# A change to a kernel

A Trainium2 kernel in raw Bass. Each change is traced through the code before it is run; then its result is given, and at the end why.

## The inputs

From the reference program:

~~~python
kernel_name = 'mk_conv_seq_d1_conv_nchw128_aab832'
_drawn_inputs = setup_inputs
def setup_inputs(seed: int = 0):
    np.random.seed(seed)
    _w = jnp.asarray
    def _rec_inputs():
        import jax
        import jax.numpy as jnp
        _gk = jax.random.key(seed)
        x = -0.0002928 + 1 * jax.random.normal(jax.random.fold_in(_gk, 1), (8, 128, 64, 64), jnp.float32)
        return x
    x = _rec_inputs()
    def _L0_conv_setup():
        import math
        import jax, jax.numpy as jnp
        import numpy as np
        def _unfold(x, kh, kw, dh, dw, ph, pw):
            n, c, h, w = x.shape
            xp = jnp.pad(x, ((0, 0), (0, 0), (ph, ph), (pw, pw)))
            patches = jnp.stack([xp[:, :, i * dh:i * dh + h, j * dw:j * dw + w] for i in range(kh) for j in range(kw)], axis=2)
            return patches
        key = jax.random.key(seed)
        k1, k2, k3, k4 = jax.random.split(key, 4)
        n, c, h, w = (8, 128, 64, 64)
        x = jax.random.normal(k1, (n, c, h, w), dtype=jnp.float32)
        p1_w = 0.1 * jax.random.normal(k2, (1, c, h, 1), dtype=jnp.float32)
        p7_w = jax.random.normal(k3, (c, c), dtype=jnp.float32) / np.sqrt(c)
        p10_w = jax.random.normal(k4, (c * 21, c // 4), dtype=jnp.float32) / np.sqrt(c // 4)
        return {'x': x, 'p1_w': p1_w, 'p7_w': p7_w, 'p10_w': p10_w}
    _L0_conv_all = _L0_conv_setup()
    _L0_conv_in = {k: v for k, v in _L0_conv_all.items() if k in ('p1_w', 'p7_w', 'p10_w', )}
    del _L0_conv_all
    return {
        "x": x,
        "L0_conv_p1_w": _L0_conv_in["p1_w"],
        "L0_conv_p7_w": _L0_conv_in["p7_w"],
        "L0_conv_p10_w": _L0_conv_in["p10_w"],
    }
def setup_inputs(seed=0):
    import zlib
    import numpy as np
    out = dict(_drawn_inputs(seed))
    spreads = {}
    factors = {}
    for name, (base, spread) in spreads.items():
        noise = np.random.default_rng([zlib.crc32(name.encode()), seed]).standard_normal(out[name].shape)
        drawn = base * np.exp(spread * noise) if base else spread * noise
        out[name] = jnp.asarray(drawn.astype(out[name].dtype))
    for name, factor in factors.items():
        out[name] = (out[name] * factor).astype(out[name].dtype)
    return out
~~~

## The kernel

This version passes the check below.

~~~python
from contextlib import ExitStack
import concourse.bass as bass
from concourse import mybir
P = 128
N_IMG, C, H, W = 8, 128, 64, 64
GROUPS = 4
CG = C // GROUPS
KH, KW = 3, 7
TAPS = KH * KW
PIX = H * W
HALF = 512
QUARTER = 2 * HALF
ROWS_F = 16
PHASES = 4
BLOCKS = 16
BLOCKS_PAD = 18
PAIRS = 32
TILE = 64
WCOLS = 4 * TILE
SETS = 3
RB_W = W + 12
PS_W = W + 6
LO = 6
SCALE = 1.0 / ((H * W) ** 0.5 * (C * TAPS) ** 0.5)
FIFTH = -1.0 / 5.0
LAST = N_IMG - 1
UNITS = N_IMG * GROUPS
SMALL = 16 * 3
WARM = 3
F32 = mybir.dt.float32
ALU = mybir.AluOpType
ACT = mybir.ActivationFunctionType
U_0, U_2, U_3, U_1 = range(4)
V_0, V_2, V_1, V_3 = range(4)
def conv_seq_kernel(nc, x_nat, x_pix, x_conv, p1, p1T, p7T, w_tiles, out):
    with ExitStack() as ctx:
        def sb(name, shape):
            return ctx.enter_context(nc.sbuf_tensor(name, shape, F32))
        def bank(name):
            return ctx.enter_context(nc.psum_tensor(name, [P, HALF], F32))
        def sem(name):
            return ctx.enter_context(nc.semaphore(name))
        u_planes = sb("u_planes", [P, GROUPS, 4, WCOLS])
        u_sum = sb("u_sum", [P, GROUPS, WCOLS])
        xw = sb("xw", [P, 3, 2, BLOCKS_PAD, PAIRS + 1])
        v_planes = sb("v_planes", [P, 3, 4, BLOCKS_PAD, PAIRS])
        q_sb = sb("q_sb", [P, HALF])
        xn = sb("xn", [P, 4, QUARTER])
        relu_pad = sb("relu_pad", [P, 2, ROWS_F, RB_W])
        pair_sum = sb("pair_sum", [P, ROWS_F, PS_W])
        box = sb("box", [P, 4, QUARTER])
        base = sb("base", [P, 8, HALF])
        t2 = sb("t2", [P, 8, HALF])
        t1T = sb("t1T", [P, 2, BLOCKS, C])
        yT = sb("yT", [P, 2, BLOCKS, C])
        p1T_sb = sb("p1T_sb", [P, 2, C])
        p1_sb = sb("p1_sb", [P, H])
        p1_plus = sb("p1_plus", [P, H])
        p7_sb = sb("p7_sb", [P, P])
        p7_fifth = sb("p7_fifth", [P, P])
        a_part = sb("a_part", [P, P])
        aT = sb("aT", [P, 2, P])
        ps_y = [[bank(f"ps_y{s}{e}") for e in range(2)] for s in range(SETS)]
        ps_p7 = bank("ps_p7")
        ps_t13 = bank("ps_t13")
        tail_p7 = {3: ps_y[2][0], 4: ps_y[2][1], 6: ps_t13, 7: ps_y[0][1]}
        tail_t13 = [ps_y[0][0], ps_y[2][0], ps_y[2][1], ps_y[1][0], ps_y[1][1], ps_p7, ps_t13, ps_y[0][1]]
        def p7_bank(n, h):
            if n == 0 and h in (1, 3):
                return ps_t13
            return tail_p7.get(h, ps_p7) if n == LAST else ps_p7
        def t13_bank(n, h):
            if n == LAST:
                return tail_t13[h]
            return ps_y[0][0] if (n, h) == (LAST - 1, 7) else ps_t13
        def a_banks(n):
            return ps_y[(GROUPS * (n + 1) + 2) % SETS]
        w_loaded = [sem(f"w_loaded{g}") for g in range(GROUPS)]
        small_loaded = sem("small_loaded")
        xw_loaded = [sem(f"xw_loaded{b}") for b in range(3)]
        xn_loaded = [sem(f"xn_loaded{f}") for f in range(4)]
        xp_loaded = [sem(f"xp_loaded{q}") for q in range(4)]
        zeroed = sem("zeroed")
        p1_plus_ready = sem("p1_plus_ready")
        p7_scaled = sem("p7_scaled")
        p7_bank_set = sem("p7_bank_set")
        u_steps = sem("u_steps")
        u_later = sem("u_later")
        v_ready = sem("v_ready")
        early_ready = sem("early_ready")
        pq_half = sem("pq_half")
        pq_done = sem("pq_done")
        q_copied = sem("q_copied")
        seeded = sem("seeded")
        m_half = sem("m_half")
        m_done = sem("m_done")
        y_turned = sem("y_turned")
        t1_ready = sem("t1_ready")
        a_done = sem("a_done")
        a_part_ready = sem("a_part_ready")
        aT_ready = sem("aT_ready")
        relu_ready = sem("relu_ready")
        box_steps = sem("box_steps")
        x_seeded = sem("x_seeded")
        item_half = sem("item_half")
        p7_done = sem("p7_done")
        base_ready = sem("base_ready")
        t2_ready = sem("t2_ready")
        t13_done = sem("t13_done")
        out_ready = sem("out_ready")
        stored = [sem(f"stored{h}") for h in range(8)]
        U_STEPS = 3
        BOX_STEPS = 3
        def wait(eng, s, value):
            if value > 0:
                eng.wait_ge(s, value)
        block = ctx.enter_context(nc.Block())
        @block.sync
        def _(sp):
            def load_weights(g):
                sp.dma_start(u_planes[:, g, 0:3, :], w_tiles[g]).then_inc(w_loaded[g], 16)
            def load_group(u):
                if u >= UNITS:
                    return
                wait(sp, v_ready, 3 * (u - 3) + 3)
                sp.dma_start(xw[:, u % 3], x_conv[u // GROUPS, u % GROUPS]).then_inc(xw_loaded[u % 3], 16)
            def load_natural(n, f):
                wait(sp, t2_ready, 8 * (n - 1) + 2 * f + 2)
                wait(sp, base_ready, 8 * (n - 1) + 2 * f + 2)
                sp.dma_start(xn[:, f, :], x_nat[n, :, f, :]).then_inc(xn_loaded[f], 16)
            def load_pixels(n, parts_from=0, parts_to=4):
                wait(sp, a_done, n)
                for q in range(parts_from, parts_to):
                    e, j = q // 2, 8 * (q % 2)
                    sp.dma_start(t1T[:, e, j:j + 8, :], x_pix[n, :, e, j:j + 8, :]).then_inc(xp_loaded[q], 16)
            def store(n, h):
                if n < 0:
                    return
                sp.wait_ge(out_ready, 8 * n + h + 1)
                sp.dma_start(out[n, :, h * HALF:(h + 1) * HALF], base[:, h, :]).then_inc(stored[h], 16)
            load_group(0)
            load_weights(0)
            load_group(1)
            load_weights(1)
            load_weights(2)
            load_group(2)
            load_weights(3)
            sp.dma_start(p1_sb[:], p1).then_inc(small_loaded, 16)
            sp.dma_start(p7_sb[:], p7T).then_inc(small_loaded, 16)
            sp.dma_start(p1T_sb[:], p1T).then_inc(small_loaded, 16)
            load_natural(0, 0)
            load_pixels(0, 0, 2)
            load_group(3)
            load_pixels(0, 2, 4)
            load_natural(0, 1)
            load_group(4)
            load_natural(0, 2)
            load_group(5)
            load_natural(0, 3)
            load_group(6)
            for n in range(1, N_IMG):
                u = GROUPS * n
                load_group(u + 3)
                load_natural(n, 0)
                store(n - 2, 5)
                store(n - 2, 6)
                load_natural(n, 1)
                load_group(u + 4)
                store(n - 2, 7)
                load_pixels(n)
                load_natural(n, 2)
                store(n - 1, 0)
                load_group(u + 5)
                store(n - 1, 1)
                store(n - 1, 2)
                load_natural(n, 3)
                load_group(u + 6)
                store(n - 1, 3)
                store(n - 1, 4)
            for h in range(5, 8):
                store(LAST - 1, h)
            for h in range(8):
                store(LAST, h)
            for h in range(8):
                sp.wait_ge(stored[h], 16 * N_IMG)
        @block.gpsimd
        def _(pool):
            def t1_part(n, q):
                e, j = q // 4, 4 * (q % 4)
                pool.wait_ge(xp_loaded[q // 2], 16 * (n + 1))
                part = t1T[:, e, j:j + 4, :]
                nc.gpsimd.tensor_tensor(part, part, p1T_sb[:, e, :].unsqueeze(1).broadcast_to([P, 4, C]),
                                        ALU.mult).then_inc(t1_ready, 1)
            def weights(g):
                pool.wait_ge(w_loaded[g], 16)
                nc.gpsimd.tensor_tensor(u_sum[:, g, :], u_planes[:, g, U_0, :], u_planes[:, g, U_3, :],
                                        ALU.add).then_inc(u_later, 1)
                pool.wait_ge(u_later, U_STEPS * (g - 2) + 1)
                nc.gpsimd.tensor_tensor(u_planes[:, g, U_1, :], u_sum[:, g, :], u_planes[:, g, U_2, :],
                                        ALU.add).then_inc(u_later, 1)
                pool.wait_ge(u_later, U_STEPS * (g - 2) + 2)
                nc.gpsimd.tensor_tensor(u_planes[:, g, U_2, :], u_sum[:, g, :], u_planes[:, g, U_2, :],
                                        ALU.subtract).then_inc(u_later, 1)
            pool.wait_ge(v_ready, 6)
            weights(2)
            pool.wait_ge(v_ready, 9)
            weights(3)
            pool.wait_ge(small_loaded, SMALL)
            nc.gpsimd.tensor_scalar_add(p1_plus[:], p1_sb[:], 1.0).then_inc(p1_plus_ready, 1)
            for q in range(8):
                pool.wait_ge(v_ready, 9 + 3 * (q // 2))
                t1_part(0, q)
            for n in range(1, N_IMG):
                pool.wait_ge(box_steps, BOX_STEPS * (4 * n + 1) + (2 if n > 1 else 0))
                for q in range(3):
                    t1_part(n, q)
                pool.wait_ge(box_steps, BOX_STEPS * (4 * n + 2) + (1 if n > 1 else 0))
                for q in range(3, 6):
                    t1_part(n, q)
                pool.wait_ge(box_steps, BOX_STEPS * (4 * n + 2) + 3)
                for q in range(6, 8):
                    t1_part(n, q)
        @block.scalar
        def _(act):
            def copy(dst, src, scale=1.0):
                return nc.scalar.activation(dst, src, ACT.Copy, scale=scale)
            def copy_two(u):
                act.wait_ge(pq_done, u + 1)
                wait(act, seeded, 2 * u)
                copy(q_sb[:], ps_y[u % SETS][1][:], 0.5).then_inc(q_copied, 1)
            def relu(n, f):
                if n < 0:
                    return
                i = 4 * n + f
                act.wait_ge(xn_loaded[f], 16 * (n + 1))
                wait(act, box_steps, BOX_STEPS * (i - 1))
                nc.scalar.activation(relu_pad[:, i % 2, :, LO:LO + W],
                                     xn[:, f, :].rearrange("p (a b) -> p a b", b=W),
                                     ACT.Relu).then_inc(relu_ready, 1)
            def seed_x(n, h):
                if n < 0:
                    return
                i = 8 * n + h
                act.wait_ge(xn_loaded[h // 2], 16 * (n + 1))
                act.wait_ge(p7_bank_set, WARM)
                if n == 0 and h < 5:
                    wait(act, base_ready, h - 1)
                elif n < LAST or h < 3:
                    act.wait_ge(base_ready, i)
                elif h < 5:
                    act.wait_ge(y_turned, 2 * (UNITS - 2))
                elif h == 5:
                    act.wait_ge(base_ready, 8 * n + 3)
                elif h == 6:
                    act.wait_ge(out_ready, 8 * n - 1)
                else:
                    act.wait_ge(y_turned, 2 * (UNITS - 1))
                copy(p7_bank(n, h)[:], xn[:, h // 2, (h % 2) * HALF:(h % 2 + 1) * HALF]).then_inc(x_seeded, 1)
            def base_half(n, h):
                if n < 0:
                    return
                act.wait_ge(p7_done, 8 * n + h + 1)
                wait(act, stored[h], 16 * n)
                copy(base[:, h, :], p7_bank(n, h)[:]).then_inc(base_ready, 1)
            def t2_half(n, h):
                if n < 0:
                    return
                f = h // 2
                act.wait_ge(xn_loaded[f], 16 * (n + 1))
                act.wait_ge(p1_plus_ready, 1)
                wait(act, t13_done, 8 * (n - 1) + h + 1)
                for r in range(8):
                    at = (h % 2) * HALF + W * r
                    last = nc.scalar.activation(t2[:, h, W * r:W * (r + 1)], xn[:, f, at:at + W], ACT.Copy,
                                                scale=p1_plus[:, 8 * h + r:8 * h + r + 1])
                last.then_inc(t2_ready, 1)
            def first_part_of_a(n):
                if n < 0:
                    return
                act.wait_ge(a_done, n + 1)
                wait(act, aT_ready, n)
                copy(a_part[:], a_banks(n)[0][:, 0:P], SCALE).then_inc(a_part_ready, 1)
            copy_two(0)
            copy_two(1)
            act.wait_ge(small_loaded, SMALL)
            copy(p7_fifth[:], p7_sb[:], FIFTH).then_inc(p7_scaled, 1)
            relu(0, 0)
            seed_x(0, 0)
            seed_x(0, 1)
            copy_two(2)
            relu(0, 1)
            t2_half(0, 0)
            copy_two(3)
            relu(0, 2)
            t2_half(0, 1)
            for n in range(1, N_IMG):
                u = GROUPS * n
                if n == 1:
                    base_half(0, 0)
                    seed_x(0, 2)
                    base_half(0, 1)
                    seed_x(0, 3)
                    copy_two(4)
                    relu(0, 3)
                    t2_half(0, 2)
                    base_half(0, 2)
                    seed_x(0, 4)
                    base_half(0, 3)
                    t2_half(0, 3)
                    relu(1, 0)
                    first_part_of_a(0)
                    base_half(0, 4)
                    seed_x(0, 5)
                    base_half(0, 5)
                    seed_x(0, 6)
                    copy_two(5)
                    t2_half(0, 4)
                    t2_half(0, 5)
                else:
                    relu(n - 1, 3)
                    base_half(n - 1, 2)
                    seed_x(n - 1, 3)
                    t2_half(n - 1, 2)
                    base_half(n - 1, 3)
                    seed_x(n - 1, 4)
                    copy_two(u)
                    t2_half(n - 1, 3)
                    relu(n, 0)
                    base_half(n - 1, 4)
                    seed_x(n - 1, 5)
                    t2_half(n - 1, 4)
                    first_part_of_a(n - 1)
                    base_half(n - 1, 5)
                    seed_x(n - 1, 6)
                    copy_two(u + 1)
                    t2_half(n - 1, 5)
                relu(n, 1)
                base_half(n - 1, 6)
                seed_x(n - 1, 7)
                t2_half(n - 1, 6)
                base_half(n - 1, 7)
                seed_x(n, 0)
                copy_two(u + 2)
                t2_half(n - 1, 7)
                relu(n, 2)
                base_half(n, 0)
                seed_x(n, 1)
                t2_half(n, 0)
                base_half(n, 1)
                seed_x(n, 2)
                copy_two(u + 3)
                t2_half(n, 1)
            seed_x(LAST, 3)
            seed_x(LAST, 4)
            relu(LAST, 3)
            t2_half(LAST, 2)
            base_half(LAST, 2)
            seed_x(LAST, 5)
            base_half(LAST, 3)
            t2_half(LAST, 3)
            seed_x(LAST, 6)
            seed_x(LAST, 7)
            t2_half(LAST, 4)
            base_half(LAST, 4)
            for h in range(5, 8):
                t2_half(LAST, h)
            base_half(LAST, 5)
            base_half(LAST, 6)
            first_part_of_a(LAST)
            base_half(LAST, 7)
        @block.vector
        def _(dve):
            def weights(g):
                dve.wait_ge(w_loaded[g], 16)
                nc.vector.tensor_tensor(u_sum[:, g, :], u_planes[:, g, U_0, :], u_planes[:, g, U_3, :],
                                        ALU.add).then_inc(u_steps, 1)
                dve.wait_ge(u_steps, U_STEPS * g + 1)
                nc.vector.tensor_tensor(u_planes[:, g, U_1, :], u_sum[:, g, :], u_planes[:, g, U_2, :],
                                        ALU.add).then_inc(u_steps, 1)
                dve.wait_ge(u_steps, U_STEPS * g + 2)
                nc.vector.tensor_tensor(u_planes[:, g, U_2, :], u_sum[:, g, :], u_planes[:, g, U_2, :],
                                        ALU.subtract).then_inc(u_steps, 1)
            def early_planes(u):
                planes_load(u)
                if u == 0:
                    nc.vector.tensor_tensor(v_planes[:, u, V_2], xw[:, u, 1, :, 0:PAIRS], xw[:, u, 0, :, 1:PAIRS + 1],
                                            ALU.subtract).then_inc(early_ready, 1)
                else:
                    second = xw[:, u, 0, :, 1:PAIRS + 1].unsqueeze(1).broadcast_to([P, 2, BLOCKS_PAD, PAIRS])
                    nc.vector.tensor_tensor(v_planes[:, u, V_0:V_2 + 1], xw[:, u, :, :, 0:PAIRS], second,
                                            ALU.subtract).then_inc(early_ready, 1)
                nc.vector.tensor_tensor(v_planes[:, u, V_1], xw[:, u, 1, :, 0:PAIRS], xw[:, u, 0, :, 1:PAIRS + 1],
                                        ALU.add).then_inc(early_ready, 1)
            def early_planes_rest():
                nc.vector.tensor_tensor(v_planes[:, 0, V_0], xw[:, 0, 0, :, 0:PAIRS], xw[:, 0, 0, :, 1:PAIRS + 1],
                                        ALU.subtract).then_inc(v_ready, 1)
                for u in range(2):
                    nc.vector.tensor_tensor(v_planes[:, u, V_3], xw[:, u, 1, :, 1:PAIRS + 1], xw[:, u, 1, :, 0:PAIRS],
                                            ALU.subtract).then_inc(v_ready, 2 + u)
            def planes_load(u):
                dve.wait_ge(xw_loaded[u % 3], 16 * (u // 3 + 1))
                wait(dve, m_done, u - 2)
            def planes_low(u):
                if u >= UNITS:
                    return
                b = u % 3
                planes_load(u)
                second = xw[:, b, 0, :, 1:PAIRS + 1].unsqueeze(1).broadcast_to([P, 2, BLOCKS_PAD, PAIRS])
                nc.vector.tensor_tensor(v_planes[:, b, V_0:V_2 + 1], xw[:, b, :, :, 0:PAIRS], second,
                                        ALU.subtract).then_inc(v_ready, 1)
            def planes_high(u):
                if u >= UNITS:
                    return
                b = u % 3
                nc.vector.tensor_tensor(v_planes[:, b, V_1], xw[:, b, 1, :, 0:PAIRS], xw[:, b, 0, :, 1:PAIRS + 1],
                                        ALU.add).then_inc(v_ready, 1)
                nc.vector.tensor_tensor(v_planes[:, b, V_3], xw[:, b, 1, :, 1:PAIRS + 1], xw[:, b, 1, :, 0:PAIRS],
                                        ALU.subtract).then_inc(v_ready, 1)
            def seeds(u):
                one, two = ps_y[u % SETS]
                dve.wait_ge(pq_done, u + 1)
                dve.wait_ge(q_copied, u + 1)
                nc.vector.scalar_tensor_tensor(out=two[:], in0=one[:], scalar=0.5, in1=q_sb[:], op0=ALU.mult,
                                               op1=ALU.add).then_inc(seeded, 1)
                dve.wait_ge(seeded, 2 * u + 1)
                nc.vector.scalar_tensor_tensor(out=one[:], in0=one[:], scalar=0.5, in1=q_sb[:], op0=ALU.mult,
                                               op1=ALU.subtract).then_inc(seeded, 1)
            def turn_y(u):
                if u < 0:
                    return
                n, g = u // GROUPS, u % GROUPS
                dve.wait_ge(m_done, u + 1)
                wait(dve, a_done, n)
                for e in range(2):
                    nc.vector.transpose(yT[:, e, :, CG * g:CG * (g + 1)], ps_y[u % SETS][e][:].rearrange(
                        "p (j r) -> p j r", r=PAIRS)).then_inc(y_turned, 1)
            def box_pairs(n, f):
                if n < 0:
                    return
                i = 4 * n + f
                dve.wait_ge(relu_ready, i + 1)
                wait(dve, box_steps, BOX_STEPS * (i - 1) + 2)
                r = relu_pad[:, i % 2]
                nc.vector.tensor_tensor(pair_sum[:], r[:, :, 0:PS_W], r[:, :, 3:3 + PS_W],
                                        ALU.add).then_inc(box_steps, 1)
            def box_fours(n, f):
                if n < 0:
                    return
                dve.wait_ge(box_steps, BOX_STEPS * (4 * n + f) + 1)
                wait(dve, p7_done, 8 * (n - 1) + 2 * f + 2)
                nc.vector.tensor_tensor(box[:, f, :].rearrange("p (a b) -> p a b", b=W), pair_sum[:, :, 0:W],
                                        pair_sum[:, :, 6:6 + W], ALU.add).then_inc(box_steps, 1)
            def box_last(n, f):
                if n < 0:
                    return
                i = 4 * n + f
                dst = box[:, f, :].rearrange("p (a b) -> p a b", b=W)
                dve.wait_ge(box_steps, BOX_STEPS * i + 2)
                nc.vector.tensor_tensor(dst, dst, relu_pad[:, i % 2, :, 12:12 + W], ALU.add).then_inc(box_steps, 1)
            def second_part_of_a(n):
                if n < 0:
                    return
                dve.wait_ge(a_done, n + 1)
                dve.wait_ge(a_part_ready, n + 1)
                wait(dve, t13_done, 8 * (n - 1))
                nc.vector.scalar_tensor_tensor(out=aT[:, n % 2, :], in0=a_banks(n)[1][:, 0:P], scalar=SCALE,
                                               in1=a_part[:], op0=ALU.mult, op1=ALU.add).then_inc(aT_ready, 1)
            def max_half(n, h):
                if n < 0:
                    return
                dve.wait_ge(t13_done, 8 * n + h + 1)
                dve.wait_ge(base_ready, 8 * n + h + 1)
                nc.vector.tensor_tensor(base[:, h, :], t13_bank(n, h)[:], base[:, h, :],
                                        ALU.max).then_inc(out_ready, 1)
            def box_sums(n, f):
                box_pairs(n, f)
                box_fours(n, f)
                box_last(n, f)
            nc.vector.memset(relu_pad[:, 1], 0.0).then_inc(zeroed, 1)
            nc.vector.memset(relu_pad[:, 0], 0.0).then_inc(zeroed, 1)
            early_planes(0)
            weights(0)
            early_planes(1)
            weights(1)
            early_planes_rest()
            seeds(0)
            planes_low(2)
            planes_high(2)
            seeds(1)
            turn_y(0)
            box_pairs(0, 0)
            planes_low(3)
            planes_high(3)
            seeds(2)
            box_fours(0, 0)
            turn_y(1)
            box_last(0, 0)
            planes_low(4)
            planes_high(4)
            seeds(3)
            turn_y(2)
            box_sums(0, 1)
            for n in range(1, N_IMG):
                u = GROUPS * n
                if n > 1:
                    turn_y(u - 2)
                planes_low(u + 1)
                max_half(n - 2, 5)
                planes_high(u + 1)
                if n == 2:
                    box_pairs(1, 2)
                if n > 1:
                    box_fours(n - 1, 2)
                    box_last(n - 1, 2)
                max_half(n - 2, 6)
                seeds(u)
                turn_y(u - 1)
                if n == 1:
                    box_sums(0, 2)
                planes_low(u + 2)
                max_half(n - 2, 7)
                planes_high(u + 2)
                if n == 1:
                    box_pairs(0, 3)
                    second_part_of_a(0)
                    box_fours(0, 3)
                    box_last(0, 3)
                    box_pairs(1, 0)
                else:
                    box_sums(n - 1, 3)
                    second_part_of_a(n - 1)
                    box_sums(n, 0)
                max_half(n - 1, 0)
                seeds(u + 1)
                turn_y(u)
                planes_low(u + 3)
                max_half(n - 1, 1)
                planes_high(u + 3)
                if n == 1:
                    box_fours(1, 0)
                    box_last(1, 0)
                else:
                    box_pairs(n, 1)
                    box_fours(n, 1)
                max_half(n - 1, 2)
                seeds(u + 2)
                turn_y(u + 1)
                planes_low(u + 4)
                max_half(n - 1, 3)
                planes_high(u + 4)
                if n == 1:
                    box_sums(1, 1)
                else:
                    box_last(n, 1)
                    box_pairs(n, 2)
                max_half(n - 1, 4)
                seeds(u + 3)
            turn_y(UNITS - 2)
            max_half(LAST - 1, 5)
            box_fours(LAST, 2)
            box_last(LAST, 2)
            max_half(LAST - 1, 6)
            box_pairs(LAST, 3)
            turn_y(UNITS - 1)
            box_fours(LAST, 3)
            box_last(LAST, 3)
            max_half(LAST - 1, 7)
            second_part_of_a(LAST)
            for h in range(8):
                max_half(LAST, h)
        @block.tensor
        def _(pe):
            def rows_of(half):
                return slice(TILE * half, TILE * half + TILE)
            def tiles(dst, u, half, weights, data, i, start=False):
                rows = rows_of(half)
                for pair in range(2):
                    jw = i if half else i + pair
                    k = 2 * pair + i
                    last = nc.tensor.matmul(
                        dst[TILE * pair:TILE * pair + TILE, :],
                        u_planes[rows, u % GROUPS, weights, TILE * k:TILE * k + TILE],
                        v_planes[rows, u % 3, data, jw:jw + BLOCKS, :].rearrange("p j r -> p (j r)"),
                        start=start, stop=False, skip_group_check=True)
                return last
            def half_product(dst, weights, data, half, start=False):
                rows = rows_of(half)
                for pair in range(2):
                    cols = slice(TILE * pair, TILE * pair + TILE)
                    last = nc.tensor.matmul(dst[cols, 0:data.shape[-1]], weights[rows, cols], data[rows, :],
                                            start=start, stop=False, skip_group_check=True)
                return last
            def one_two(u, first, i):
                if u >= UNITS:
                    return
                one, two = ps_y[u % SETS]
                if first and i == 0:
                    if u < 2:
                        pe.wait_ge(early_ready, 2 * u + 2)
                        pe.wait_ge(u_steps, U_STEPS * (u + 1))
                    else:
                        pe.wait_ge(v_ready, 3 * u + 2)
                        if u < GROUPS:
                            pe.wait_ge(u_later, U_STEPS * (u - 1))
                    wait(pe, y_turned, 2 * (u - SETS) + 2)
                    if u % GROUPS == 2:
                        wait(pe, aT_ready, u // GROUPS)
                if first:
                    tiles(one, u, 0, U_1, V_1, i, i == 0)
                    last = tiles(two, u, 1, U_2, V_2, i, i == 0)
                    if i:
                        last.then_inc(pq_half, 1)
                else:
                    if i == 0:
                        pe.wait_ge(pq_half, u + 1)
                    tiles(two, u, 0, U_2, V_2, i)
                    last = tiles(one, u, 1, U_1, V_1, i)
                    if i:
                        last.then_inc(pq_done, 1)
            def zero_three(u, first, i):
                if u < 0:
                    return
                even, odd = ps_y[u % SETS]
                if first:
                    if i == 0:
                        pe.wait_ge(seeded, 2 * u + 2)
                        pe.wait_ge(v_ready, 3 * u + 3)
                    tiles(even, u, 0, U_0, V_0, i)
                    last = tiles(odd, u, 1, U_3, V_3, i)
                    if i:
                        last.then_inc(m_half, 1)
                else:
                    if i == 0:
                        pe.wait_ge(m_half, u + 1)
                    tiles(odd, u, 0, U_3, V_3, i)
                    last = tiles(even, u, 1, U_0, V_0, i)
                    if i:
                        last.then_inc(m_done, 1)
            def y_times_t1(n, tiles_from=0, tiles_to=2 * BLOCKS):
                if n < 0:
                    return
                if tiles_from == 0:
                    pe.wait_ge(y_turned, 8 * n + 8)
                    pe.wait_ge(t1_ready, 8 * n + 8)
                for t in range(tiles_from, tiles_to):
                    e, j = t // BLOCKS, t % BLOCKS
                    for half in range(2):
                        last = half_product(a_banks(n)[half], yT[:, e, j, :], t1T[:, e, j, :], half, t == 0)
                if tiles_to == 2 * BLOCKS:
                    last.then_inc(a_done, 1)
            def p7_rows(n, h, half):
                if half == 0:
                    pe.wait_ge(box_steps, BOX_STEPS * (4 * n + h // 2 + 1))
                    if n == 0 and h == 0:
                        pe.wait_ge(p7_scaled, 1)
                    pe.wait_ge(x_seeded, 8 * n + h + 1)
                return half_product(p7_bank(n, h), p7_fifth,
                                    box[:, h // 2, (h % 2) * HALF:(h % 2 + 1) * HALF], half)
            def t13_rows(n, h, half, first=False):
                if first:
                    pe.wait_ge(aT_ready, n + 1)
                    pe.wait_ge(t2_ready, 8 * n + h + 1)
                    if (n, h) == (0, 0):
                        pe.wait_ge(base_ready, 4)
                    if n < LAST:
                        wait(pe, out_ready, 8 * n + h - (t13_bank(n, h) is not ps_t13))
                    if (n, h) == (LAST - 1, 7):
                        pe.wait_ge(y_turned, 2 * (UNITS - 1))
                return half_product(t13_bank(n, h), aT[:, n % 2, :], t2[:, h, :], half, first)
            def outputs_first(p, t, item):
                for n, h in (p,):
                    if n >= 0:
                        last = p7_rows(n, h, 0)
                for n, h in (t,):
                    if n >= 0:
                        last = t13_rows(n, h, 1, True)
                if p[0] >= 0:
                    last.then_inc(item_half, 1)
            def outputs_second(p, t, item):
                if p[0] >= 0:
                    pe.wait_ge(item_half, item)
                if t[0] >= 0:
                    t13_rows(*t, 0).then_inc(t13_done, 1)
                if p[0] >= 0:
                    p7_rows(*p, 1).then_inc(p7_done, 1)
            def early_rows(h, half):
                return half_product(p7_bank(0, h), p7_fifth, box[:, h // 2, (h % 2) * HALF:(h % 2 + 1) * HALF], half)
            def early_first(h):
                pe.wait_ge(box_steps, BOX_STEPS * (h // 2 + 1))
                pe.wait_ge(p7_scaled, 1)
                pe.wait_ge(x_seeded, h + 2)
                early_rows(h, 0)
                early_rows(h + 1, 1).then_inc(item_half, 2)
            def early_second(h):
                pe.wait_ge(item_half, h + 2)
                early_rows(h, 1).then_inc(p7_done, 1)
                early_rows(h + 1, 0).then_inc(p7_done, 1)
            def slot(u, p_a, t_a, p_b, t_b, turned=None):
                item_a, item_b = 8 * p_a[0] + p_a[1] + 1, 8 * p_b[0] + p_b[1] + 1
                outputs_first(p_a, t_a, item_a)
                one_two(u, True, 0)
                outputs_second(p_a, t_a, item_a)
                if turned is not None:
                    y_times_t1(turned)
                one_two(u, True, 1)
                zero_three(u - 1, True, 0)
                zero_three(u - 1, True, 1)
                outputs_first(p_b, t_b, item_b)
                one_two(u, False, 0)
                outputs_second(p_b, t_b, item_b)
                one_two(u, False, 1)
                zero_three(u - 1, False, 0)
                zero_three(u - 1, False, 1)
            pe.wait_ge(zeroed, 1)
            zeros = relu_pad[:, 1].rearrange("p a b -> p (a b)")
            for bank_set in (ps_t13, ps_p7, ps_p7):
                nc.tensor.matmul(bank_set[:], zeros[:, 0:P], zeros[:, 0:HALF], start=True,
                                 stop=True).then_inc(p7_bank_set, 1)
            for u in range(2):
                for first in (True, False):
                    one_two(u, first, 0)
                    one_two(u, first, 1)
            for first in (True, False):
                zero_three(0, first, 0)
                zero_three(0, first, 1)
            for u in range(2, 4):
                for first in (True, False):
                    one_two(u, first, 0)
                    one_two(u, first, 1)
                    zero_three(u - 1, first, 0)
                    zero_three(u - 1, first, 1)
            early_first(0)
            one_two(4, True, 0)
            early_second(0)
            one_two(4, True, 1)
            zero_three(3, True, 0)
            zero_three(3, True, 1)
            one_two(4, False, 0)
            one_two(4, False, 1)
            zero_three(3, False, 0)
            early_first(2)
            zero_three(3, False, 1)
            early_second(2)
            one_two(5, True, 0)
            one_two(5, True, 1)
            y_times_t1(0)
            outputs_first((0, 4), (-1, 7), 5)
            zero_three(4, True, 0)
            outputs_second((0, 4), (-1, 7), 5)
            zero_three(4, True, 1)
            one_two(5, False, 0)
            outputs_first((0, 5), (0, 0), 6)
            one_two(5, False, 1)
            outputs_second((0, 5), (0, 0), 6)
            zero_three(4, False, 0)
            zero_three(4, False, 1)
            for n in range(1, N_IMG):
                u = GROUPS * n
                if n > 1:
                    slot(u, (n - 1, 2), (n - 2, 5), (n - 1, 3), (n - 2, 6))
                    slot(u + 1, (n - 1, 4), (n - 2, 7), (n - 1, 5), (n - 1, 0), n - 1)
                slot(u + 2, (n - 1, 6), (n - 1, 1), (n - 1, 7), (n - 1, 2))
                slot(u + 3, (n, 0), (n - 1, 3), (n, 1), (n - 1, 4))
            done = 8 * LAST
            p_a, t_a, p_b, t_b, p_c, t_c = ((LAST, 2), (LAST - 1, 5), (LAST, 3), (LAST - 1, 6), (LAST, 4), (LAST - 1, 7))
            outputs_first(p_a, t_a, done + 3)
            zero_three(UNITS - 1, True, 0)
            outputs_second(p_a, t_a, done + 3)
            zero_three(UNITS - 1, True, 1)
            outputs_first(p_b, t_b, done + 4)
            zero_three(UNITS - 1, False, 0)
            outputs_second(p_b, t_b, done + 4)
            zero_three(UNITS - 1, False, 1)
            outputs_first(p_c, t_c, done + 5)
            outputs_second(p_c, t_c, done + 5)
            y_times_t1(LAST, 0, BLOCKS)
            p7_rows(LAST, 5, 0)
            p7_rows(LAST, 6, 0).then_inc(item_half, 1)
            y_times_t1(LAST, BLOCKS, BLOCKS + 8)
            pe.wait_ge(item_half, done + 6)
            p7_rows(LAST, 5, 1).then_inc(p7_done, 1)
            p7_rows(LAST, 7, 0).then_inc(item_half, 1)
            y_times_t1(LAST, BLOCKS + 8, 2 * BLOCKS)
            pe.wait_ge(item_half, done + 7)
            p7_rows(LAST, 6, 1).then_inc(p7_done, 1)
            p7_rows(LAST, 7, 1).then_inc(p7_done, 1)
            def bank_free(h):
                held = {1: 3, 2: 4, 5: 5, 6: 6, 7: 7}.get(h)
                if held is not None:
                    pe.wait_ge(base_ready, 8 * LAST + held + 1)
                else:
                    pe.wait_ge(out_ready, 8 * LAST)
            def last_first(h):
                bank_free(h)
                bank_free(h + 1)
                t13_rows(LAST, h, 0, True)
                t13_rows(LAST, h + 1, 1, True).then_inc(item_half, 1)
            def last_second(h):
                pe.wait_ge(item_half, done + 8 + h // 2)
                t13_rows(LAST, h, 1).then_inc(t13_done, 1)
                t13_rows(LAST, h + 1, 0).then_inc(t13_done, 1)
            last_first(0)
            last_first(2)
            last_second(0)
            last_first(4)
            last_second(2)
            last_first(6)
            last_second(4)
            last_second(6)
def weight_tiles(p10):
    import numpy as np
    w = p10.reshape(GROUPS, CG, KH, KW, CG)
    out = np.zeros((GROUPS, PHASES, CG, KH, 2, 2, 2, CG), p10.dtype)
    for t in range(PHASES):
        for pair in range(2):
            for i in range(2):
                for s in range(2):
                    jw = i if t >= 2 else i + pair
                    dw = PHASES * jw + t - (2 * pair + s)
                    if 0 <= dw < KW:
                        out[:, t, :, :, pair, i, s, :] = w[:, :, :, dw, :]
    return np.ascontiguousarray(out[:, :, :, [0, 1, 2]].reshape(GROUPS, P, KH, WCOLS))
def kernel(**inputs):
    import numpy as np
    import concourse.bacc as bacc
    from concourse.bass_utils import run_bass_kernel_spmd
    x = np.asarray(inputs["x"])
    p1 = np.asarray(inputs["L0_conv_p1_w"])
    p7 = np.asarray(inputs["L0_conv_p7_w"])
    p10 = np.asarray(inputs["L0_conv_p10_w"])
    x_pix = np.ascontiguousarray(
        x.reshape(N_IMG, C, PAIRS, 2, BLOCKS, PHASES).transpose(0, 5, 2, 3, 4, 1)).reshape(N_IMG, P, 2, BLOCKS, C)
    xp = np.pad(x, ((0, 0), (0, 0), (1, 1), (3, PHASES * BLOCKS_PAD - W - 3)))
    x_conv = np.ascontiguousarray(
        xp.reshape(N_IMG, GROUPS, CG, PAIRS + 1, 2, BLOCKS_PAD, PHASES).transpose(0, 1, 6, 2, 4, 5, 3)).reshape(
            N_IMG, GROUPS, P, 2, BLOCKS_PAD, PAIRS + 1)
    p1_rows = p1.reshape(C, PAIRS, 2).transpose(1, 2, 0)
    arrays = {
        "x_nat": np.ascontiguousarray(x.reshape(N_IMG, C, 4, QUARTER)),
        "x_pix": x_pix,
        "x_conv": x_conv,
        "p1": np.ascontiguousarray(p1.reshape(C, H)),
        "p1T": np.ascontiguousarray(np.broadcast_to(p1_rows, (PHASES, PAIRS, 2, C))).reshape(P, 2, C),
        "p7T": np.ascontiguousarray(p7.T),
        "w_tiles": weight_tiles(p10),
    }
    nc = bacc.Bacc("TRN2", target_bir_lowering=False, num_devices=1)
    args = [nc.dram_tensor(name, a.shape, F32, kind="ExternalInput").ap() for name, a in arrays.items()]
    out = nc.dram_tensor("out", (N_IMG, C, PIX), F32, kind="ExternalOutput").ap()
    conv_seq_kernel(nc, *args, out)
    result = run_bass_kernel_spmd(nc, [arrays], core_ids=[0]).results[0]["out"]
    return np.ascontiguousarray(result).reshape(N_IMG, C, H, W)
~~~

## The check

Each version is built for the chip and then run in the instruction-level simulator with its race detector on. The run must end, and the outputs must be finite and agree with the reference within bounds. A version can fail by a data race, a semaphore race, a deadlock, NaN or inf, wrong values, a read of memory that it has not written, or a refusal by the build. The simulator fills memory that was never written with NaN and refuses most reads of bytes that still belong to an earlier tile.

## Change 1, to the kernel above

~~~diff
--- before.py
+++ after.py
@@ -58,7 +58,6 @@
         p1_plus = sb("p1_plus", [P, H])
         p7_sb = sb("p7_sb", [P, P])
         p7_fifth = sb("p7_fifth", [P, P])
-        a_part = sb("a_part", [P, P])
         aT = sb("aT", [P, 2, P])
         ps_y = [[bank(f"ps_y{s}{e}") for e in range(2)] for s in range(SETS)]
         ps_p7 = bank("ps_p7")
@@ -97,7 +96,7 @@
         y_turned = sem("y_turned")
         t1_ready = sem("t1_ready")
         a_done = sem("a_done")
-        a_part_ready = sem("a_part_ready")
+        p1_scaled = sem("p1_scaled")
         aT_ready = sem("aT_ready")
         relu_ready = sem("relu_ready")
         box_steps = sem("box_steps")
@@ -138,10 +137,10 @@
                     return
                 sp.wait_ge(out_ready, 8 * n + h + 1)
                 sp.dma_start(out[n, :, h * HALF:(h + 1) * HALF], base[:, h, :]).then_inc(stored[h], 16)
+            load_weights(0)
             load_group(0)
-            load_weights(0)
+            load_weights(1)
             load_group(1)
-            load_weights(1)
             load_weights(2)
             load_group(2)
             load_weights(3)
@@ -207,6 +206,7 @@
             weights(3)
             pool.wait_ge(small_loaded, SMALL)
             nc.gpsimd.tensor_scalar_add(p1_plus[:], p1_sb[:], 1.0).then_inc(p1_plus_ready, 1)
+            pool.wait_ge(p1_scaled, 1)
             for q in range(8):
                 pool.wait_ge(v_ready, 9 + 3 * (q // 2))
                 t1_part(0, q)
@@ -274,15 +274,10 @@
                     last = nc.scalar.activation(t2[:, h, W * r:W * (r + 1)], xn[:, f, at:at + W], ACT.Copy,
                                                 scale=p1_plus[:, 8 * h + r:8 * h + r + 1])
                 last.then_inc(t2_ready, 1)
-            def first_part_of_a(n):
-                if n < 0:
-                    return
-                act.wait_ge(a_done, n + 1)
-                wait(act, aT_ready, n)
-                copy(a_part[:], a_banks(n)[0][:, 0:P], SCALE).then_inc(a_part_ready, 1)
             copy_two(0)
             copy_two(1)
             act.wait_ge(small_loaded, SMALL)
+            copy(p1T_sb[:], p1T_sb[:], SCALE).then_inc(p1_scaled, 1)
             copy(p7_fifth[:], p7_sb[:], FIFTH).then_inc(p7_scaled, 1)
             relu(0, 0)
             seed_x(0, 0)
@@ -308,14 +303,30 @@
                     base_half(0, 3)
                     t2_half(0, 3)
                     relu(1, 0)
-                    first_part_of_a(0)
                     base_half(0, 4)
                     seed_x(0, 5)
                     base_half(0, 5)
                     seed_x(0, 6)
                     copy_two(5)
                     t2_half(0, 4)
-                    t2_half(0, 5)
+                elif n == 2:
+                    relu(1, 3)
+                    base_half(1, 2)
+                    seed_x(1, 3)
+                    t2_half(1, 1)
+                    base_half(1, 3)
+                    seed_x(1, 4)
+                    copy_two(8)
+                    t2_half(1, 2)
+                    relu(2, 0)
+                    base_half(1, 4)
+                    seed_x(1, 5)
+                    t2_half(1, 3)
+                    t2_half(1, 4)
+                    base_half(1, 5)
+                    seed_x(1, 6)
+                    copy_two(9)
+                    t2_half(1, 5)
                 else:
                     relu(n - 1, 3)
                     base_half(n - 1, 2)
@@ -329,44 +340,49 @@
                     base_half(n - 1, 4)
                     seed_x(n - 1, 5)
                     t2_half(n - 1, 4)
-                    first_part_of_a(n - 1)
                     base_half(n - 1, 5)
                     seed_x(n - 1, 6)
                     copy_two(u + 1)
                     t2_half(n - 1, 5)
+                late = n == 1
                 relu(n, 1)
                 base_half(n - 1, 6)
                 seed_x(n - 1, 7)
-                t2_half(n - 1, 6)
+                t2_half(n - 1, 6 - late)
                 base_half(n - 1, 7)
                 seed_x(n, 0)
                 copy_two(u + 2)
-                t2_half(n - 1, 7)
+                t2_half(n - 1, 7 - late)
                 relu(n, 2)
                 base_half(n, 0)
                 seed_x(n, 1)
-                t2_half(n, 0)
+                if late:
+                    t2_half(n - 1, 7)
+                else:
+                    t2_half(n, 0)
                 base_half(n, 1)
                 seed_x(n, 2)
                 copy_two(u + 3)
-                t2_half(n, 1)
+                if late:
+                    t2_half(n, 0)
+                else:
+                    t2_half(n, 1)
             seed_x(LAST, 3)
             seed_x(LAST, 4)
             relu(LAST, 3)
             t2_half(LAST, 2)
             base_half(LAST, 2)
             seed_x(LAST, 5)
+            t2_half(LAST, 3)
             base_half(LAST, 3)
-            t2_half(LAST, 3)
             seed_x(LAST, 6)
             seed_x(LAST, 7)
-            t2_half(LAST, 4)
             base_half(LAST, 4)
-            for h in range(5, 8):
+            for h in range(4, 7):
                 t2_half(LAST, h)
             base_half(LAST, 5)
+            t2_half(LAST, 7)
             base_half(LAST, 6)
-            first_part_of_a(LAST)
             base_half(LAST, 7)
         @block.vector
         def _(dve):
@@ -457,14 +473,13 @@
                 dst = box[:, f, :].rearrange("p (a b) -> p a b", b=W)
                 dve.wait_ge(box_steps, BOX_STEPS * i + 2)
                 nc.vector.tensor_tensor(dst, dst, relu_pad[:, i % 2, :, 12:12 + W], ALU.add).then_inc(box_steps, 1)
-            def second_part_of_a(n):
+            def sum_of_a(n):
                 if n < 0:
                     return
                 dve.wait_ge(a_done, n + 1)
-                dve.wait_ge(a_part_ready, n + 1)
                 wait(dve, t13_done, 8 * (n - 1))
-                nc.vector.scalar_tensor_tensor(out=aT[:, n % 2, :], in0=a_banks(n)[1][:, 0:P], scalar=SCALE,
-                                               in1=a_part[:], op0=ALU.mult, op1=ALU.add).then_inc(aT_ready, 1)
+                upper, lower = a_banks(n)
+                nc.vector.tensor_tensor(aT[:, n % 2, :], upper[:, 0:P], lower[:, 0:P], ALU.add).then_inc(aT_ready, 1)
             def max_half(n, h):
                 if n < 0:
                     return
@@ -478,10 +493,10 @@
                 box_last(n, f)
             nc.vector.memset(relu_pad[:, 1], 0.0).then_inc(zeroed, 1)
             nc.vector.memset(relu_pad[:, 0], 0.0).then_inc(zeroed, 1)
+            weights(0)
             early_planes(0)
-            weights(0)
+            weights(1)
             early_planes(1)
-            weights(1)
             early_planes_rest()
             seeds(0)
             planes_low(2)
@@ -522,13 +537,13 @@
                 planes_high(u + 2)
                 if n == 1:
                     box_pairs(0, 3)
-                    second_part_of_a(0)
+                    sum_of_a(0)
                     box_fours(0, 3)
                     box_last(0, 3)
                     box_pairs(1, 0)
                 else:
                     box_sums(n - 1, 3)
-                    second_part_of_a(n - 1)
+                    sum_of_a(n - 1)
                     box_sums(n, 0)
                 max_half(n - 1, 0)
                 seeds(u + 1)
@@ -559,13 +574,13 @@
             max_half(LAST - 1, 5)
             box_fours(LAST, 2)
             box_last(LAST, 2)
+            turn_y(UNITS - 1)
             max_half(LAST - 1, 6)
             box_pairs(LAST, 3)
-            turn_y(UNITS - 1)
             box_fours(LAST, 3)
             box_last(LAST, 3)
             max_half(LAST - 1, 7)
-            second_part_of_a(LAST)
+            sum_of_a(LAST)
             for h in range(8):
                 max_half(LAST, h)
         @block.tensor
@@ -648,8 +663,8 @@
                         last = half_product(a_banks(n)[half], yT[:, e, j, :], t1T[:, e, j, :], half, t == 0)
                 if tiles_to == 2 * BLOCKS:
                     last.then_inc(a_done, 1)
-            def p7_rows(n, h, half):
-                if half == 0:
+            def p7_rows(n, h, half, first=False):
+                if first:
                     pe.wait_ge(box_steps, BOX_STEPS * (4 * n + h // 2 + 1))
                     if n == 0 and h == 0:
                         pe.wait_ge(p7_scaled, 1)
@@ -670,7 +685,7 @@
             def outputs_first(p, t, item):
                 for n, h in (p,):
                     if n >= 0:
-                        last = p7_rows(n, h, 0)
+                        last = p7_rows(n, h, 0, True)
                 for n, h in (t,):
                     if n >= 0:
                         last = t13_rows(n, h, 1, True)
@@ -713,8 +728,8 @@
                 zero_three(u - 1, False, 1)
             pe.wait_ge(zeroed, 1)
             zeros = relu_pad[:, 1].rearrange("p a b -> p (a b)")
-            for bank_set in (ps_t13, ps_p7, ps_p7):
-                nc.tensor.matmul(bank_set[:], zeros[:, 0:P], zeros[:, 0:HALF], start=True,
+            for bank_set in (ps_t13, ps_p7, ps_p7[:, 0:HALF // 2]):
+                nc.tensor.matmul(bank_set[:], zeros[:, 0:P], zeros[:, 0:bank_set.shape[-1]], start=True,
                                  stop=True).then_inc(p7_bank_set, 1)
             for u in range(2):
                 for first in (True, False):
@@ -769,21 +784,21 @@
             zero_three(UNITS - 1, True, 1)
             outputs_first(p_b, t_b, done + 4)
             zero_three(UNITS - 1, False, 0)
-            outputs_second(p_b, t_b, done + 4)
             zero_three(UNITS - 1, False, 1)
             outputs_first(p_c, t_c, done + 5)
+            outputs_second(p_b, t_b, done + 4)
             outputs_second(p_c, t_c, done + 5)
-            y_times_t1(LAST, 0, BLOCKS)
-            p7_rows(LAST, 5, 0)
-            p7_rows(LAST, 6, 0).then_inc(item_half, 1)
-            y_times_t1(LAST, BLOCKS, BLOCKS + 8)
+            y_times_t1(LAST, 0, BLOCKS + 6)
+            p7_rows(LAST, 6, 0, True)
+            p7_rows(LAST, 5, 1, True).then_inc(item_half, 1)
+            y_times_t1(LAST, BLOCKS + 6, BLOCKS + 12)
             pe.wait_ge(item_half, done + 6)
-            p7_rows(LAST, 5, 1).then_inc(p7_done, 1)
-            p7_rows(LAST, 7, 0).then_inc(item_half, 1)
-            y_times_t1(LAST, BLOCKS + 8, 2 * BLOCKS)
+            p7_rows(LAST, 5, 0).then_inc(p7_done, 1)
+            p7_rows(LAST, 7, 1, True).then_inc(item_half, 1)
+            y_times_t1(LAST, BLOCKS + 12, 2 * BLOCKS)
             pe.wait_ge(item_half, done + 7)
             p7_rows(LAST, 6, 1).then_inc(p7_done, 1)
-            p7_rows(LAST, 7, 1).then_inc(p7_done, 1)
+            p7_rows(LAST, 7, 0).then_inc(p7_done, 1)
             def bank_free(h):
                 held = {1: 3, 2: 4, 5: 5, 6: 6, 7: 7}.get(h)
                 if held is not None:
~~~

### Trace

1. Hunks in order.
 - The SBUF buffer `a_part` goes, and semaphore `a_part_ready` becomes `p1_scaled`.
 - SP loads `load_weights(0)` and `load_weights(1)` before groups 0 and 1.
 - Pool waits for `p1_scaled` before `t1_part(0, 0)`.
 - ACT loses `first_part_of_a` and scales `p1T_sb` in place by SCALE.
 - ACT shifts `t2_half` calls for n = 1 and n = 2 and in the tail.
 - DVE's `sum_of_a` adds two PSUM banks into `aT`. `weights` now precedes `early_planes`. `turn_y(UNITS - 1)` precedes `max_half(LAST - 1, 6)`.
 - PE's `p7_rows` waits on `first` instead of `half == 0`. The third warm matmul covers `ps_p7[:, 0:HALF // 2]`. The tail order of p7 and y products changes.

2. SP and DVE start. Groups 0..2 and the weights have no positive waits, and each has its own semaphore. `weights(0)` takes `u_steps` 1, 2, 3 and `weights(1)` takes 4, 5, 6. PE still waits for both `early_ready` 2u+2 and `u_steps` 3(u+1). The swap is harmless.

3. Who orders the in-place scaling? ACT waits `small_loaded` 48, all three loads, then increments `p1_scaled`. Pool waits for 1 before any read of `p1T_sb`. Pool's other read before that wait is `p1_sb`, a different buffer. SCALE enters t1T once, so A carries it once. Ordered and algebraically equal.

4. The `t2_half` order. n = 1 emits (0,2), (0,3), (0,4), then with late = 1 (0,5), (0,6), (0,7), (1,0). n = 2 emits (1,1) to (1,5), then (1,6), (1,7), (2,0), (2,1). Nothing is skipped or repeated.
 - PE needs `t2_ready` 6 and 7 in slot 8 and 8 in slot 9. ACT gives 6 before `copy_two(6)`, 7 just after it, and 8 before `base_half(1, 1)`.
 - SP's `load_natural(1, 2)` needs 6 and precedes `relu(1, 2)`; (0,5) lies ahead of that relu. `load_natural(1, 3)` needs 8, met before `relu(1, 3)`.
 - `t2_half(1, 5)` waits `t13_done` 6, which slot 8 gives.
 No cycle appears.

5. The PE tail, done = 56. `outputs_first(p_b)` writes rows 0-63 into `ps_y[2][0]` and rows 64-127 into `ps_t13`, making `item_half` 60. `outputs_first(p_c)` uses `ps_y[2][1]` and `ps_y[0][0]`, making 61. The delayed second halves wait 60 and then 61, so two row tiles never meet in a bank.
 - Next, (7,6) half 0 goes to `ps_t13` and (7,5) half 1 to `ps_p7`, giving 62. (7,5) half 0 follows wait 62. (7,7) half 1 to `ps_y[0][1]` gives 63, and (7,6) half 1 and (7,7) half 0 follow wait 63.
 - Each p7 item waits for its seed and box in its first visited half, through `first=True`. `p7_done` ends at 64. `last_first(0)` raises `item_half` to 64, which `last_second(0)` expects.
 - The y ranges 0..22, 22..28, 28..32 cover all 32 tiles once, and `a_done` rises once.

6. Does DVE's earlier `turn_y(31)` block? It waits `m_done` 32. PE gets there needing `out_ready` 54 and `box_steps` 90, both given by DVE before `turn_y(31)`, and `x_seeded` 60, whose seed needs `y_turned` 60. `outputs_first(p_c)` needs 93 box steps, from `box_last(LAST, 2)`, also earlier. ACT's `seed_x(LAST, 6)` needs `out_ready` 55; DVE reaches `max_half(6, 6)` after `t13_done` 55, which hangs on nothing later. The tail t2 waits go to 56, given by `outputs_second(p_c)`. It progresses.

7. Waits lost with `first_part_of_a`. The next writer of `a_banks(n)` is unit 4(n+1)+2, which waits `aT_ready` n+1. DVE's sum is now the only reader of both banks, so that wait covers both. In the tail, h = 3 and 4 use `ps_y[1]` after `aT_ready` 8. Ordered.

8. Operands of the new sum: `tensor_tensor(aT[:, n % 2, :], upper[:, 0:P], lower[:, 0:P], ALU.add)`. Both are `ps_y` banks, so both tensor inputs are PSUM. The Trainium skill's PSUM page states that a VectorE instruction may take at most one tensor input from PSUM, and that with two the second reads as zeros with no error. By that rule `aT` loses `lower`, the contribution of contraction rows 64-127, in every image. The other `tensor_tensor` and `scalar_tensor_tensor` calls pair PSUM with SBUF (`q_sb`, `base`). Whether the builder refuses it or the simulator models the zeros is not shown by the code.

9. Warm matmuls. `for bank_set in (ps_t13, ps_p7, ps_p7[:, 0:HALF // 2])`, all `start=True`. The second sets written-bits on columns 0..511 of `ps_p7`. The third starts again: the PSUM page says `first_mm` clears bits over the whole 2 KiB bank on the written quadrants, and sets only the columns written. M = 128 touches all four quadrants. After it, columns 0..255 are set and 256..511 are clear.
 - Does anything set them before use? The first user is item (0,0), since `p7_bank(0, 0)` is `ps_p7`. `seed_x(0, 0)` is an ACT copy, which does not change bits.
 - `early_first(0)` then runs `early_rows(0, 0)` with `start=False`. On columns 0..255 it adds to x. On 256..511 the bit is clear, so it overwrites x and sets the bit. `early_rows(0, 1)` then adds.
 - `base_half(0, 0)` copies -box/5 products without x for pixels 256..511 of image 0, all 128 channels. x has unit spread, so the error is of order one wherever base wins or should win the max.
 - Later items find all bits set, so the damage stays in that item. `ps_t13` keeps its full warm matmul.

10. Weighing. Synchronisation closes everywhere traced. Two faults remain: the lost seed from the shortened warm matmul, finite and independent of schedule, and the two-PSUM add, which gives finite wrong values or else a refusal. Data in columns 256..511 was written, so NaN is not expected. The forecast is wrong values, with a refusal of step 8's operand pair as second choice.

Verdict before the run: it gives wrong values (chance of passing: 21 in 100).

### Result

The version was refused by the build.

~~~text
AssertionError: tensor_tensor: in0 and in1 cannot both be in PSUM; an instruction reads at most one non-scalar input from PSUM (copy one to SBUF first)
  line 865, in kernel: conv_seq_kernel(nc, *args, out)
  line 387, in conv_seq_kernel: @block.vector
  line 540, in _: sum_of_a(0)
  line 482, in sum_of_a: nc.vector.tensor_tensor(aT[:, n % 2, :], upper[:, 0:P], lower[:, 0:P], ALU.add).then_inc(aT_ready, 1)
~~~

## Trying a fix

Step 8 found it: the refused `in0` and `in1` are `upper` and `lower` at `sum_of_a(0)`, line 482. One must reach SBUF first; `aT`'s free half serves, so ACT stays relieved. The build hid step 9's short warm matmul, so the full one now runs last.

~~~diff
--- before.py
+++ after.py
@@ -98,4 +98,5 @@
         a_done = sem("a_done")
         p1_scaled = sem("p1_scaled")
+        a_copied = sem("a_copied")
         aT_ready = sem("aT_ready")
         relu_ready = sem("relu_ready")
@@ -480,5 +481,8 @@
                 wait(dve, t13_done, 8 * (n - 1))
                 upper, lower = a_banks(n)
-                nc.vector.tensor_tensor(aT[:, n % 2, :], upper[:, 0:P], lower[:, 0:P], ALU.add).then_inc(aT_ready, 1)
+                total = aT[:, n % 2, :]
+                nc.vector.tensor_copy(total, upper[:, 0:P]).then_inc(a_copied, 1)
+                dve.wait_ge(a_copied, n + 1)
+                nc.vector.tensor_tensor(total, lower[:, 0:P], total, ALU.add).then_inc(aT_ready, 1)
             def max_half(n, h):
                 if n < 0:
@@ -729,5 +733,5 @@
             pe.wait_ge(zeroed, 1)
             zeros = relu_pad[:, 1].rearrange("p a b -> p (a b)")
-            for bank_set in (ps_t13, ps_p7, ps_p7[:, 0:HALF // 2]):
+            for bank_set in (ps_t13, ps_p7[:, 0:HALF // 2], ps_p7):
                 nc.tensor.matmul(bank_set[:], zeros[:, 0:P], zeros[:, 0:bank_set.shape[-1]], start=True,
                                  stop=True).then_inc(p7_bank_set, 1)
~~~

The add now has one PSUM input, and `a_copied` n + 1 orders it after the copy. The existing `t13_done` wait protects that half of `aT`; `aT_ready` still rises once per image, after both banks are read. The full `ps_p7` matmul leaves all 512 columns' bits set, and `p7_bank_set` still reaches 3. One semaphore is added. The remaining risk is an ordering fault in the moved tail or a build refusal in PE's code, not reached before; both look unlikely. Chance of passing: 86 in 100.

The patched version passed the check.

The run confirms that the patched version builds and passes the check; it was not run on a chip. The patch cures the refused add and keeps it off ACT, giving up the single-instruction sum: DVE now copies, waits and adds for each image. The reordered warm matmuls were not tested alone, so the run does not prove step 9.

## Why change 1 failed

The builder's rule decides the case: one instruction reads at most one non-scalar input from PSUM. The Trainium skill's PSUM page states the same limit for VectorE tensor inputs. Both banks of `a_banks(n)` come from `bank`, which calls `nc.psum_tensor`. Before the change, `first_part_of_a` copied one of them into `a_part` in SBUF, so `second_part_of_a` read only one operand from PSUM.

On a chip. The build refuses this version, so no program exists and nothing reaches a chip.

The trace in hindsight. Step 8 found the operand pair and quoted the right rule, but left open whether the builder enforces it. Step 10 then ranked the refusal second. A build check comes before any simulated value, so a certain breach of a stated operand rule should have ranked above the arithmetic fault of step 9. The printed clues were the `psum_tensor` allocation in `bank` and the removed `a_part`, which kept one input in SBUF. The check's own list also names a refusal by the build. Two loose sentences change no conclusion: in step 3 Pool also reads `u_planes` and `u_sum` before the wait, and in step 8 many of the other `tensor_tensor` calls read SBUF alone.

Step 9's fault was never run by itself, because the build stopped in the vector block and the patch then removed it. The pass of the patched version agrees with the ordering argued in steps 5 and 7.

To carry over. When a change gives a VectorE instruction new inputs, for example by removing a PSUM-to-SBUF copy, count its non-scalar PSUM inputs, whether they lie in one bank or in two. With two, rank a build refusal ahead of any fault in values.
